# A change to a kernel

A Trainium2 kernel in Tile for eight cores. Each change is traced through the code before it is run; then its result is given, and at the end why.

## The inputs

From the reference program:

~~~python
kernel_name = 'mk_hybrid_d1_jaxref_r4_30c344'
~~~

The reference program's inputs, by name, type and shape, before any split over the cores:

~~~text
L0_attn_a_x: bfloat16 [16, 1024, 256]
L0_attn_a_log_Lam_real: bfloat16 [64]
L0_attn_a_Lam_imag: bfloat16 [64]
L0_attn_a_B_real: bfloat16 [64, 256]
L0_attn_a_B_imag: bfloat16 [64, 256]
L0_attn_a_C_real: bfloat16 [256, 64]
L0_attn_a_C_imag: bfloat16 [256, 64]
L0_attn_a_D: bfloat16 [256]
L0_attn_a_log_dt: bfloat16 [1]
L0_attn_a_W_out: bfloat16 [256, 256]
L0_attn_a_b_out: bfloat16 [256]
L0_attn_b_Wqkv: bfloat16 [256, 768]
L0_attn_b_bqkv: bfloat16 [768]
L0_attn_b_Wproj: bfloat16 [256, 256]
L0_attn_b_bproj: bfloat16 [256]
L0_ffn_cn_w1: bfloat16 [256, 256]
L0_ffn_cn_b1: bfloat16 [256]
L0_ffn_cn_w2: bfloat16 [256, 128]
L0_ffn_cn_b2: bfloat16 [128]
L0_ffn_cn_w3: bfloat16 [128, 64]
L0_ffn_cn_b3: bfloat16 [64]
L0_ffn_cn_w4: bfloat16 [64, 1]
L0_ffn_cn_b4: bfloat16 [1]
L0_ffn_gc_w1: bfloat16 [256, 128]
L0_ffn_gc_b1: bfloat16 [128]
L0_ffn_gc_w2: bfloat16 [128, 64]
L0_ffn_gc_b2: bfloat16 [64]
L0_ffn_gc_w3: bfloat16 [64, 1]
L0_ffn_gc_b3: bfloat16 [1]
L0_ffn_adaptive_range: bfloat16 [1]
~~~

## The kernel

This version passes the check below. Lines that stand in the diff are not repeated here, as marked.

~~~python
import math
from contextlib import ExitStack, nullcontext
import concourse.bass as bass
import concourse.tile as tile
from concourse import mybir
BF = mybir.dt.bfloat16
F32 = mybir.dt.float32
I32 = mybir.dt.int32
ALU = mybir.AluOpType
ACT = mybir.ActivationFunctionType
EPS = 1e-5
NB = 2
NBLK = 8
T = 1024
C = 256
def input_shard_spec():
    return {"L0_attn_a_x": (("core_a", "core_b", "hbm"), None, None)}
BANKS = [
    [(0, 0, 512, 0)],
    [(0, 512, 512, 0)],
    [(1, 128, 512, 0)],
    [(1, 640, 384, 0), (7, 896, 128, 384)],
    [(2, 256, 512, 0)],
    [(2, 768, 256, 0), (6, 768, 256, 256)],
    [(3, 384, 512, 0)],
    [(3, 896, 128, 0), (5, 640, 384, 128)],
    [(4, 512, 512, 0)],
]
DIAG = {0: 0, 2: 0, 4: 0, 6: 0, 8: 0, 3: 384, 5: 256, 7: 128}
def _locate(kb, qb):
    q = qb * 128
    for bank, segs in enumerate(BANKS):
        for k, q0, n, off in segs:
            if k == kb and q0 <= q < q0 + n:
                return bank, off + q - q0
    raise AssertionError
def kernel(tc: tile.TileContext, ins: dict, outs: list) -> None:
    nc = tc.nc
    out = outs[0]
    A = {k[len("L0_"):]: v[:] for k, v in ins.items()}
    es = ExitStack()
    with es:
        P1 = es.enter_context(tc.sbuf_pool(name="persist", bufs=1))
        W1 = es.enter_context(tc.sbuf_pool(name="work", bufs=1))
        W2 = es.enter_context(tc.sbuf_pool(name="ptiles", bufs=2))
# ... lines 46 to 68 stand in the diff
            return P1.tile(shape, dt, name=name, tag=name)
        dma = nc.sync.dma_start
        dmg = nc.gpsimd.dma_start
        V = nc.vector
        G = nc.gpsimd
        S = nc.scalar
        MM = nc.tensor.matmul
        xb = pt([128, NB, NBLK, C], BF, "xb")
        x_in = A["attn_a_x"].rearrange("b (n p) d -> b p n d", p=128)
        col = lambda ap: ap.unsqueeze(1)
        lam = pt([128, 4], BF, "lam")
        bri = pt([128, C], BF, "bri")
        S.dma_start(out=xb[:, 0, 0:4, :], in_=x_in[0][:, 0:4, :])
        for h in range(2):
            dma(out=lam[h * 64:h * 64 + 64, 1:2], in_=col(A["attn_a_Lam_imag"]))
        dma(out=lam[:, 2:3], in_=A["attn_a_log_dt"].partition_broadcast(128))
        S.dma_start(out=xb[:, 0, 4:8, :], in_=x_in[0][:, 4:8, :])
        for h in range(2):
            dma(out=lam[h * 64:h * 64 + 64, 0:1], in_=col(A["attn_a_log_Lam_real"]))
        dma(out=bri[0:64, :], in_=A["attn_a_B_real"][:, :])
        dma(out=bri[64:128, :], in_=A["attn_a_B_imag"][:, :])
        wo = pt([128, 2, C], BF, "wo")
        dma(out=wo[:], in_=A["attn_a_W_out"].rearrange("(c p) h -> p c h", p=128))
        cri = pt([128, 2, 128], BF, "cri")
        dma(out=cri[:, :, 0:64], in_=A["attn_a_C_real"].rearrange("(c p) n -> p c n", p=128))
        dma(out=cri[:, :, 64:128], in_=A["attn_a_C_imag"].rearrange("(c p) n -> p c n", p=128))
        dvec = pt([128, 2], BF, "dvec")
        dma(out=dvec[:], in_=A["attn_a_D"].rearrange("(c p) -> p c", p=128))
        bmat = pt([128, 2, C], BF, "bmat")
        V.memset(bmat[:], 0.0)
        dma(out=bmat[0:1, 0, :], in_=A["attn_a_b_out"].unsqueeze(0))
        dma(out=xb[:, 1], in_=x_in[1])
        ident = pt([128, 128], BF, "ident")
        V.memset(ident[:], 1.0)
        ang = W2.tile([128, 4, T], F32, name="ang", tag="ptile")
        iot, u, v, hs = (ang[:, i] for i in range(4))
        G.iota(iot, pattern=[[1, T]], base=0, channel_multiplier=0,
               allow_small_or_imprecise_dtypes=True)
        G.affine_select(out=ident[:], in_=ident[:], pattern=[[1, 128]], compare_op=ALU.is_equal,
                        fill=0.0, base=0, channel_multiplier=-1)
        w1 = pt([128, 2, C], BF, "w1")
        dma(out=w1[:], in_=A["ffn_cn_w1"].rearrange("(c p) n -> p c n", p=128))
        w2 = pt([128, 2, 128], BF, "w2")
        dma(out=w2[:], in_=A["ffn_cn_w2"].rearrange("(c p) n -> p c n", p=128))
        w3 = pt([128, 64], BF, "w3")
        dma(out=w3[:], in_=A["ffn_cn_w3"][:, :])
        w4c = pt([128, 2], BF, "w4c")
        bias = pt([128, 12], BF, "bias")
        dma(out=bias[:, 0:2], in_=A["ffn_cn_b1"].rearrange("(c p) -> p c", p=128))
        dma(out=bias[:, 2:3], in_=col(A["ffn_cn_b2"]))
        for h in range(2):
            dma(out=bias[h * 64:h * 64 + 64, 3:4], in_=col(A["ffn_cn_b3"]))
            dma(out=w4c[h * 64:h * 64 + 64, 0:1], in_=A["ffn_cn_w4"][:, :])
        dma(out=bias[:, 4:5], in_=A["ffn_cn_b4"].partition_broadcast(128))
        g1 = pt([128, 2, 128], BF, "g1")
        dma(out=g1[:], in_=A["ffn_gc_w1"].rearrange("(c p) n -> p c n", p=128))
        g2 = pt([128, 64], BF, "g2")
        dma(out=g2[:], in_=A["ffn_gc_w2"][:, :])
        dma(out=bias[:, 5:6], in_=col(A["ffn_gc_b1"]))
        dma(out=bias[0:64, 6:7], in_=col(A["ffn_gc_b2"]))
        dma(out=w4c[0:64, 1:2], in_=A["ffn_gc_w3"][:, :])
        dma(out=bias[:, 7:8], in_=A["ffn_gc_b3"].partition_broadcast(128))
        dma(out=bias[:, 8:9], in_=A["ffn_adaptive_range"].partition_broadcast(128))
        wqkv = pt([128, 2, 3, 16, 16], BF, "wqkv")
        dma(out=wqkv[:].rearrange("p c s j d -> p c (s j d)"),
            in_=A["attn_b_Wqkv"].rearrange("(c p) n -> p c n", p=128))
        wpj = pt([128, 2, C], BF, "wpj")
        dma(out=wpj[:], in_=A["attn_b_Wproj"].rearrange("(c p) n -> p c n", p=128))
        dma(out=bmat[0:1, 1, :], in_=A["attn_b_bproj"].unsqueeze(0))
        bq32 = pt([32, 2, 16], BF, "bq32")
        V.memset(bq32[:], 0.0)
        bview = A["attn_b_bqkv"].rearrange("(s j d) -> s d j", s=3, d=16)
        dma(out=bq32[0:16, 0, :], in_=bview[0])
        dma(out=bq32[16:32, 0, :], in_=bview[2])
        dma(out=bq32[0:16, 1, :], in_=bview[1])
        sgn = pt([128, 2], F32, "sgn")
        V.memset(sgn[0:64, 0:1], 1.0)
        V.memset(sgn[64:128, 0:1], -1.0)
        V.tensor_scalar(sgn[:, 1:2], sgn[:, 0:1], -1.0, None, op0=ALU.mult)
        ones = pt([128, 128], BF, "ones")
        V.memset(ones[:], 1.0)
        omean = pt([128, 1], BF, "omean")
# ... lines 151 to 161 stand in the diff
        S.activation(dt_, lf[:, 2:3], ACT.Exp)
        V.tensor_tensor(lf[:, 7:8], lf[:, 1:2], dt_, op=ALU.mult)
        MAGIC = 12582912.0
        I2P = 1.0 / (2 * math.pi)
        C1, C2 = 6.28125, 2 * math.pi - 6.28125
        C2a = float(round(C2 * 2 ** 19) / 2 ** 19)
        C3 = C2 - C2a
        V.tensor_scalar(lf[:, 8:9], lf[:, 7:8], I2P, MAGIC, op0=ALU.mult, op1=ALU.add)
        V.tensor_scalar(lf[:, 8:9], lf[:, 8:9], -MAGIC, None, op0=ALU.add)
        V.scalar_tensor_tensor(lf[:, 9:10], lf[:, 8:9], -C1, lf[:, 7:8], op0=ALU.mult, op1=ALU.add)
        V.scalar_tensor_tensor(lf[:, 9:10], lf[:, 8:9], -C2a, lf[:, 9:10], op0=ALU.mult, op1=ALU.add)
        V.scalar_tensor_tensor(lf[:, 9:10], lf[:, 8:9], -C3, lf[:, 9:10], op0=ALU.mult, op1=ALU.add)
        V.tensor_scalar(lf[:, 10:11], lf[:, 9:10], I2P, None, op0=ALU.mult)
        V.tensor_copy(lf[:, 0:1], lam[:, 0:1])
        S.activation(lf[:, 4:5], lf[:, 0:1], ACT.Exp)
        V.tensor_tensor(lf[:, 5:6], lf[:, 4:5], dt_, op=ALU.mult)
        S.activation(lf[:, 6:7], lf[:, 5:6], ACT.Exp, scale=-1.0)
        sinT = pt([128, T], BF, "sinT")
        cosT = pt([128, T], BF, "cosT")
        V.tensor_scalar(u, iot, lf[:, 10:11], None, op0=ALU.mult)
        V.tensor_scalar(v, u, MAGIC, -MAGIC, op0=ALU.add, op1=ALU.add)
        V.tensor_tensor(u, u, v, op=ALU.subtract)
# ... lines 184 to 190 stand in the diff
        V.tensor_scalar(ndt, dt_, -1.0, None, op0=ALU.mult)
        for c in range(2):
            ps = EP.small(BF)
            nc.tensor.transpose(ps[:, 0:128], bri[:, c * 128:(c + 1) * 128], ident[:])
            V.tensor_scalar(bT[:, c, :], ps[:, 0:128], dt_, None, op0=ALU.mult)
            V.tensor_scalar(bTs[:, c, 0:64], ps[:, 64:128], dt_, None, op0=ALU.mult)
            V.tensor_scalar(bTs[:, c, 64:128], ps[:, 0:64], ndt, None, op0=ALU.mult)
        V.tensor_scalar(cosT[:], v, -2.0, 1.0, op0=ALU.mult, op1=ALU.add)
        magT = lf[:, 6:7].to_broadcast([128, T])
        woT = pt([128, 2, C], BF, "woT")
        woD = pt([128, 2, C], BF, "woD")
        wAB = pt([128, 2, C], BF, "wAB")
        dv32 = pt([128, 2], F32, "dv32")
        ca = pt([128, 2, 128], BF, "ca")
        cb = pt([128, 2, 128], BF, "cb")
        def ssm_out_params(env):
            G.tensor_copy(dv32[:], dvec[:])
            G.tensor_copy(ca[:, :, 0:64], cri[:, :, 0:64])
            G.tensor_scalar(ca[:, :, 64:128], cri[:, :, 64:128], -1.0, None, op0=ALU.mult)
            G.tensor_scalar(cb[:, :, 0:64], cri[:, :, 64:128], -1.0, None, op0=ALU.mult)
            G.tensor_scalar(cb[:, :, 64:128], cri[:, :, 0:64], -1.0, None, op0=ALU.mult)
            for hc in range(2):
                ps = EP.small(BF)
                for oc in range(2):
                    nc.tensor.transpose(ps[:, oc * 128:(oc + 1) * 128], wo[:, oc, hc * 128:(hc + 1) * 128], ident[:])
                S.copy(woT[:, hc, :], ps[:, 0:256])
                S.activation(woD[:, hc, :], ps[:, 0:256], ACT.Copy, scale=dv32[:, hc:hc + 1])
            for i, cc in enumerate((ca, cb)):
                ps = EP.small()
                for hc in range(2):
                    MM(ps[:, 0:256], cc[:, hc, :], woT[:, hc, :], start=hc == 0, stop=hc == 1)
                S.copy(wAB[:, i, :], ps[:, 0:256])
        w4r = pt([128, 128], BF, "w4r")
        g3r = pt([64, 128], BF, "g3r")
        w4f = pt([128, 2], F32, "w4f")
        bf = pt([128, 12], F32, "bf")
        cB = bf[:, 9:10]
        spos = pt([128, 128], BF, "spos")
        sneg = pt([128, 128], BF, "sneg")
        qvw = pt([128, 2, 16, 32], BF, "qvw")
        kw = pt([128, 2, 16, 32], BF, "kw")
        bqk = pt([128, 2, 16], F32, "bqk")
        rep = pt([32, 128], BF, "rep")
        def ffn_params():
            G.tensor_scalar(w1[64:128, 1, :], w1[64:128, 1, :], -1.0, None, op0=ALU.mult)
            G.tensor_copy(w4f[:, 0:1], w4c[:, 0:1])
            G.tensor_copy(w4f[0:64, 1:2], w4c[0:64, 1:2])
            G.tensor_copy(bf[:, 0:6], bias[:, 0:6])
            G.tensor_copy(bf[0:64, 6:7], bias[0:64, 6:7])
            G.tensor_copy(bf[:, 7:9], bias[:, 7:9])
            G.tensor_scalar(bf[:, 4:5], bf[:, 4:5], 0.5, None, op0=ALU.mult)
            G.tensor_scalar(bf[:, 7:8], bf[:, 7:8], 0.5, None, op0=ALU.mult)
            G.tensor_scalar(cB, bf[:, 8:9], 0.3, None, op0=ALU.mult)
            V.tensor_scalar(w4r[:], ones[:], w4f[:, 0:1], None, op0=ALU.mult)
            V.tensor_scalar(g3r[:], ones[0:64, :], w4f[0:64, 1:2], None, op0=ALU.mult)
            V.tensor_scalar(spos[:], ident[:], sgn[:, 0:1], None, op0=ALU.mult)
            V.tensor_scalar(sneg[:], ident[:], sgn[:, 1:2], None, op0=ALU.mult)
        def att_params():
            G.memset(kw[:], 0.0)
            for c in range(2):
                G.tensor_copy(qvw[:, c, :, 0:16], wqkv[:, c, 0])
                G.tensor_copy(qvw[:, c, :, 16:32], wqkv[:, c, 2])
# ... lines 253 to 268 stand in the diff
            V.tensor_tensor(t[:, 2], st[:, :, 2], st[:, :, 5], op=ALU.add)
# ... lines 270 to 456 stand in the diff
                        for kb in range(NBLK):
                            nc.tensor.transpose(ps[:, kb * 128:(kb + 1) * 128],
# ... lines 459 to 468 stand in the diff
                    MM(ps[:, i * 512 + off:i * 512 + off + cnt],
                       kT[b][32 * g:32 * g + 16, hg, kb * 128:(kb + 1) * 128],
                       qvT[b][32 * g:32 * g + 16, hg, q0:q0 + cnt],
                       start=True, stop=True, tile_position=(32 * g, 0))
            pv = ptile[:, bank].rearrange("p i n -> p (i n)")
            with after("ffn1_1" if b == 0 else "att_0"):
                exp = S.activation(pv, ps[:], ACT.Exp, scale=0.25)
            if pair == 7 and bank == 8:
                last[f"att_{b}"] = exp
            if bank in DIAG:
                d = DIAG[bank]
                G.affine_select(out=ptile[:, bank, :, d:d + 128], in_=ptile[:, bank, :, d:d + 128],
                                pattern=[[0, 2], [1, 128]], compare_op=ALU.is_ge, fill=0.0,
                                base=0, channel_multiplier=-1)
        def pv_steps(env, b, pair, ptile, ysb):
            hg, gp = divmod(pair, 2)
            ps = env.small()
            ov = ps[:, 0:272].rearrange("p (i q e) -> p i q e", i=2, q=8)
            for i in range(2):
                for qb in range(NBLK):
                    for kb in range(qb + 1):
                        bank, off = _locate(kb, qb)
                        MM(ov[:, i, qb, :], ptile[:, bank, i, off:off + 128],
                           vaug[b][:, hg, kb, gp * 2 + i, :], start=kb == 0, stop=kb == qb)
                        yield
            rv = rr[:, b, pair, :].rearrange("p (i q) -> p i q", i=2)
            V.reciprocal(rv, ov[:, :, :, 16])
            h = hg * 4 + gp * 2
# ... lines 497 to 527 stand in the diff
                every = last["every"] = P1.tile([128, 8, NBLK, C], BF, name="every", tag="kq")
            with tc.collective(replica_groups=[list(range(8))], shared_outs=[every[:]], sems=1) as cc:
                (recv,) = cc.sems
                cc.remote_dma_broadcast_einops(every[:].rearrange("p r n d -> p r (n d)"), mine[:].rearrange("p n d -> p (n d)"),
                                               remote_sem=recv, repeat="R p f -> S p R f")
                cc.wait_inc(recv, 16, acquire=[every[:]])
            for r in range(8):
                eng = nc.sync if r % 2 else nc.scalar
                eng.dma_start(out=out[2 * r + b].rearrange("(n p) d -> p n d", p=128), in_=every[:, r])
        def weave(*gens):
            live = [[t, g] for t, g in gens]
            while live:
                e = min(live, key=lambda e: e[0])
                try:
                    e[0] += next(e[1])
# ... lines 543 to 567 stand in the diff
~~~

## The check

Each version is built for the chip and then run in the instruction-level simulator with its race detector on. The run must end, and the outputs must be finite and agree with the reference within bounds. A version can fail by a data race, a semaphore race, a deadlock, NaN or inf, wrong values, a read of memory that it has not written, or a refusal by the build. The simulator fills memory that was never written with NaN and refuses most reads of bytes that still belong to an earlier tile. Tile gives a tile its slot at its first write; tiles of one tag take their slots in the order in which the code first writes them, while other ready work may be reordered; a deadlock over slots is found when the kernel is built.

## Change 1, to the kernel above

~~~diff
--- before.py
+++ after.py
@@ -46,23 +46,23 @@
         PS = es.enter_context(tc.psum_pool(name="ps", bufs=1))
         count = [0]
         class Env:
-            def __init__(self, w, bigs, smalls):
-                self.w, self.bigs, self.smalls = w, bigs, smalls
+            def __init__(self, bigs, smalls):
+                self.bigs, self.smalls = bigs, smalls
                 self.nb = self.ns = 0
             def tile(self, shape, dt, bank):
                 count[0] += 1
                 nm = f"acc{count[0]}"
                 return PS.tile(shape, dt, name=nm, tag=nm, offset=bank * 2048)
-            def big(self):
+            def bank(self):
                 self.nb += 1
-                return self.tile([128, self.w], F32, self.bigs[self.nb % len(self.bigs)])
+                return self.tile([128, 512], F32, self.bigs[self.nb % len(self.bigs)])
+            def pair(self):
+                self.nb += 1
+                return self.tile([128, 1024], F32, self.bigs[self.nb % len(self.bigs)])
             def small(self, dt=F32):
                 self.ns += 1
                 return self.tile([128, 512 if dt == F32 else 1024], dt, self.smalls[self.ns % len(self.smalls)])
-        EP = Env(1024, [0, 2], [4])
-        EQ = Env(512, [5, 6], [7])
-        EA = Env(1024, [0, 2, 4], [6])
-        EB = Env(512, [7], [7])
+        EP = Env([0], [4, 5, 6, 7])
         def wt(shape, dt, name, b):
             return W1.tile(shape, dt, name=f"{name}_{b}", tag=f"{name}_{b}")
         def pt(shape, dt, name):
@@ -151,11 +151,11 @@
         V.memset(omean[:], 1.0 / 1024.0)
         negh = pt([128, NBLK], F32, "negh")
         V.memset(negh[:], -0.5)
-        def ln_stats(src, st, i0, i1):
-            for i in range(i0, i1):
-                V.bn_stats(st[:, i, :], src[:, i, :])
-        st0 = wt([128, NBLK, 6], F32, "bst", 0)
-        ln_stats(xb[:, 0], st0, 0, 4)
+        def ln_stats(src, st, hf):
+            for i in range(4):
+                V.bn_stats(st[:, i, :], src[:, hf * 4 + i, :])
+        st0 = [wt([128, 4, 6], F32, f"bst{h}", 0) for h in range(2)]
+        ln_stats(xb[:, 0], st0[0], 0)
         lf = pt([128, 16], F32, "lf")
         V.tensor_copy(lf[:, 1:3], lam[:, 1:3])
         dt_ = lf[:, 3:4]
@@ -184,7 +184,7 @@
         S.activation(hs, u, ACT.Sin, scale=3.1415925)
         S.activation(sinT[:], u, ACT.Sin, scale=6.2831845)
         S.activation(v, hs, ACT.Square)
-        ln_stats(xb[:, 0], st0, 4, 8)
+        ln_stats(xb[:, 0], st0[1], 1)
         bT = pt([128, 2, 128], BF, "bT")
         bTs = pt([128, 2, 128], BF, "bTs")
         ndt = lf[:, 11:12]
@@ -253,16 +253,18 @@
                 G.tensor_copy(kw[:, c, :, 0:16], wqkv[:, c, 1])
             for g in range(4):
                 G.tensor_copy(rep[:, 32 * g:32 * g + 32], ident[0:32, 0:32])
-            psb = EQ.small()
+            psb = EP.small()
             MM(psb[:, 0:32], rep[:], bq32[:].rearrange("p s j -> p (s j)"), start=True, stop=True)
             V.tensor_copy(bqk[:].rearrange("p s j -> p (s j)"), psb[:, 0:32])
             for b in range(NB):
                 G.memset(vaug[b][:, :, :, :, 16:17], 1.0)
-        def layernorm(src, b, eng="VG", st=None):
+        def layernorm(src, xn, b, hf, eng="VG", st=None):
+            n = 4
             if st is None:
-                st = wt([128, NBLK, 6], F32, "bst", b)
-                ln_stats(src, st, 0, NBLK)
-            t = wt([128, 8, NBLK], F32, "lnt", b)
+                st = wt([128, n, 6], F32, f"bst{hf}", b)
+                for i in range(n):
+                    V.bn_stats(st[:, i, :], src[:, hf * n + i, :])
+            t = wt([128, 8, n], F32, f"lnt{hf}", b)
             me, mo = st[:, :, 1], st[:, :, 4]
             V.tensor_tensor(t[:, 0], me, mo, op=ALU.subtract)
             V.tensor_tensor(t[:, 1], me, mo, op=ALU.add)
@@ -270,187 +272,199 @@
             V.tensor_tensor(t[:, 3], t[:, 0], t[:, 0], op=ALU.mult)
             V.scalar_tensor_tensor(t[:, 4], t[:, 3], 64.0, t[:, 2], op0=ALU.mult, op1=ALU.add)
             V.tensor_scalar(t[:, 4], t[:, 4], 1.0 / 256.0, EPS, op0=ALU.mult, op1=ALU.add)
-            G.tensor_tensor(t[:, 5], t[:, 4], negh[:], op=ALU.pow)
+            G.tensor_tensor(t[:, 5], t[:, 4], negh[:, 0:n], op=ALU.pow)
             V.scalar_tensor_tensor(t[:, 6], t[:, 1], -0.5, t[:, 5], op0=ALU.mult, op1=ALU.mult)
-            xn = wt([128, NBLK, C], BF, "xn", b)
-            for i in range(NBLK):
+            for i in range(n):
                 e = eng[i % len(eng)]
+                o, x = xn[:, hf * n + i, :], src[:, hf * n + i, :]
                 if e == "S":
-                    S.activation(xn[:, i, :], src[:, i, :], ACT.Identity, scale=t[:, 5, i:i + 1], bias=t[:, 6, i:i + 1])
+                    S.activation(o, x, ACT.Identity, scale=t[:, 5, i:i + 1], bias=t[:, 6, i:i + 1])
                 else:
-                    (V if e == "V" else G).tensor_scalar(xn[:, i, :], src[:, i, :], t[:, 5, i:i + 1], t[:, 6, i:i + 1],
+                    (V if e == "V" else G).tensor_scalar(o, x, t[:, 5, i:i + 1], t[:, 6, i:i + 1],
                                                          op0=ALU.mult, op1=ALU.add)
-            return xn
-        def transposed(env, xn, dst, signs=(None, None), act=False):
+        def transposed(env, xn, dst, hf, sign=None, act=False):
+            ps = env.small(BF)
             for c in range(2):
-                ps = env.small(BF)
-                for i in range(NBLK):
-                    nc.tensor.transpose(ps[:, i * 128:(i + 1) * 128], xn[:, i, c * 128:(c + 1) * 128], ident[:])
-                if signs[c] is not None:
-                    V.tensor_scalar(dst[:, c, :], ps[:], signs[c], None, op0=ALU.mult)
-                elif act:
-                    S.copy(dst[:, c, :], ps[:])
-                else:
-                    V.tensor_copy(dst[:, c, :], ps[:])
+                for i in range(4):
+                    nc.tensor.transpose(ps[:, c * 512 + i * 128:c * 512 + i * 128 + 128],
+                                        xn[:, hf * 4 + i, c * 128:(c + 1) * 128], ident[:])
+            d = dst[:, :, hf * 512:hf * 512 + 512]
+            if sign is not None:
+                V.tensor_copy(d[:, 0], ps[:, 0:512])
+                V.tensor_scalar(d[:, 1], ps[:, 512:1024], sign, None, op0=ALU.mult)
+            elif act:
+                S.copy(d, ps[:].rearrange("p (c t) -> p c t", c=2))
+            else:
+                V.tensor_copy(d, ps[:].rearrange("p (c t) -> p c t", c=2))
         xr = pt([128, NB, NBLK, C], F32, "xr")
         x3 = pt([128, NB, NBLK, C], F32, "x3")
-        def blocks(ap, t0, n):
-            return ap[:, t0 // 128:(t0 + n) // 128, :].rearrange("p n d -> p (n d)")
+        def blocks(ap, blk, n=2):
+            return ap[:, blk:blk + n, :].rearrange("p n d -> p (n d)")
         def ssm(env, b):
-            xn = layernorm(xb[:, b], b, eng="V" if b == 0 else "SG", st=st0 if b == 0 else None)
+            xn = wt([128, NBLK, C], BF, "xn", b)
             xT = wt([128, 2, T], BF, "xT", b)
-            transposed(env, xn, xT, act=b == 1)
-            v1 = wt([128, T], BF, "h2", b)
-            v2 = wt([128, T], BF, "th", b)
-            for t0 in range(0, T, env.w):
+            v1 = wt([128, T], BF, "h10", b)
+            v2 = wt([128, T], BF, "h11", b)
+            z = wt([128, T], BF, "ysb", b)
+            for hf in range(2):
+                layernorm(xb[:, b], xn, b, hf, eng="V" if b == 0 else "SG", st=st0[hf] if b == 0 else None)
+                transposed(env, xn, xT, hf, act=b == 1)
+            for hf in range(2):
+                sl = slice(hf * 512, hf * 512 + 512)
                 for w, tb, dst in ((bTs, sinT, v2), (bT, cosT, v1)):
-                    ps = env.big()
-                    for hf in range(env.w // 512):
-                        for c in range(2):
-                            MM(ps[:, hf * 512:hf * 512 + 512], w[:, c, :],
-                               xT[:, c, t0 + hf * 512:t0 + hf * 512 + 512], start=c == 0, stop=c == 1)
-                    V.tensor_tensor(dst[:, t0:t0 + env.w], ps[:], tb[:, t0:t0 + env.w], op=ALU.mult)
+                    ps = env.bank()
+                    for c in range(2):
+                        MM(ps[:], w[:, c, :], xT[:, c, sl], start=c == 0, stop=c == 1)
+                    V.tensor_tensor(dst[:, sl], ps[:], tb[:, sl], op=ALU.mult)
             if b == 0:
                 ssm_out_params(env)
-            z = wt([128, T], BF, "z", b)
-            p1 = wt([128, T], BF, "t1", b)
-            p2 = wt([128, T], BF, "t2", b)
-            for q in range(2):
-                sl = slice(q * 512, q * 512 + 512)
+            for hf in range(2):
+                sl = slice(hf * 512, hf * 512 + 512)
                 V.tensor_tensor(v1[:, sl], v1[:, sl], v2[:, sl], op=ALU.add)
-                V.tensor_tensor_scan(z[:, sl], magT[:, sl], v1[:, sl], 0.0 if q == 0 else z[:, 511:512],
+                V.tensor_tensor_scan(z[:, sl], magT[:, sl], v1[:, sl], 0.0 if hf == 0 else z[:, 511:512],
                                      op0=ALU.mult, op1=ALU.add)
-                V.tensor_tensor(p1[:, sl], z[:, sl], cosT[:, sl], op=ALU.mult)
-                V.tensor_tensor(p2[:, sl], z[:, sl], sinT[:, sl], op=ALU.mult)
-                for t0 in range(q * 512, q * 512 + 512, env.w // 2):
-                    ps = env.big()
-                    for i in range(env.w // 256):
-                        blk = t0 // 128 + i
-                        if blk * 128 >= T:
-                            break
+                V.tensor_tensor(v1[:, sl], z[:, sl], cosT[:, sl], op=ALU.mult)
+                V.tensor_tensor(v2[:, sl], z[:, sl], sinT[:, sl], op=ALU.mult)
+                for blk in range(hf * 4, hf * 4 + 4, 2):
+                    ps = env.bank()
+                    for i in range(2):
                         o = ps[:, i * 256:(i + 1) * 256]
-                        sb = slice(blk * 128, blk * 128 + 128)
+                        sb = slice((blk + i) * 128, (blk + i) * 128 + 128)
                         MM(o, ones[:], bmat[:, 0, :], start=True, stop=False)
-                        MM(o, ident[:], xb[:, b, blk, :], start=False, stop=False)
+                        MM(o, ident[:], xb[:, b, blk + i, :], start=False, stop=False)
                         MM(o, xT[:, 0, sb], woD[:, 0, :], start=False, stop=False)
                         MM(o, xT[:, 1, sb], woD[:, 1, :], start=False, stop=False)
-                        MM(o, p1[:, sb], wAB[:, 0, :], start=False, stop=False)
-                        MM(o, p2[:, sb], wAB[:, 1, :], start=False, stop=True)
-                    S.copy(blocks(xr[:, b], t0, env.w // 2), ps[:])
-        def ffn_norm(env, b, src):
-            xn = layernorm(src, b)
-            oq = wt([128, 2, T], BF, "oq", b)
-            transposed(env, xn, oq, (None, sgn[:, 0:1]))
-            ps = env.small()
-            for c in range(2):
-                for i in range(NBLK):
-                    MM(ps[:, c:c + 1], xn[:, i, c * 128:(c + 1) * 128], omean[:], start=i == 0, stop=i == NBLK - 1)
-            gm = wt([128, 2], BF, "gm", b)
-            V.tensor_copy(gm[:], ps[:, 0:2])
-            return oq, gm
+                        MM(o, v1[:, sb], wAB[:, 0, :], start=False, stop=False)
+                        MM(o, v2[:, sb], wAB[:, 1, :], start=False, stop=True)
+                    S.copy(blocks(xr[:, b], blk), ps[:])
         last = {}
         def after(key):
             return tc.issue_after(last[key].ins) if key in last else nullcontext()
-        def ffn_cycles(env, b, oq, gm, res, dst, name, wait=None):
-            def layer(lhs, rhs, dst, func, bias, scale=1.0, rows=False):
-                for t0 in range(0, T, env.w):
-                    ps = env.big()
-                    for hf in range(env.w // 512):
-                        cs = slice(t0 + hf * 512, t0 + hf * 512 + 512)
-                        o = ps[:, hf * 512:hf * 512 + 512]
-                        if rows:
-                            r = (t0 // 512 + hf) * 64
-                            MM(o, lhs[r:r + 64, :], rhs[r:r + 64, :], start=True, stop=True)
-                        else:
-                            for c in range(2):
-                                MM(o, lhs(c), rhs[:, c, cs], start=c == 0, stop=c == 1)
-                    with after(wait):
-                        r = S.activation(dst[:, t0:t0 + env.w], ps[:], func, bias=bias, scale=scale)
-                    yield 1.2
-                return r
-            def tiny(lhs, rhs, rows, func, bias, dst, scale=1.0):
-                ps = env.small()
+        class Ffn:
+            def __init__(self, env, b, res, dst, name, wait=None):
+                self.env, self.b, self.res, self.dst, self.name, self.wait = env, b, res, dst, name, wait
+                self.xn = wt([128, NBLK, C], BF, "xn", b)
+                self.oq = wt([128, 2, T], BF, "oq", b)
+                self.cA = None
+            def norm(self, hf):
+                layernorm(self.res, self.xn, self.b, hf)
+                transposed(self.env, self.xn, self.oq, hf, sign=sgn[:, 0:1])
+            def act(self, *args, **kw):
+                with after(self.wait):
+                    last[self.name] = S.activation(*args, **kw)
+            def tiny(self, lhs, rhs, rows, func, bias, dst, scale=1.0):
+                ps = self.env.bank()
                 for n, (l, r) in enumerate(zip(lhs, rhs)):
                     MM(ps[0:rows, 0:1], l, r, start=n == 0, stop=n == len(lhs) - 1)
-                with after(wait):
-                    S.activation(dst, ps[0:rows, 0:1], func, bias=bias, scale=scale)
-            for k in range(3):
-                h1 = wt([128, 2, T], BF, "h1", b)
-                for m in range(2):
-                    yield from layer(lambda c: w1[:, c, m * 128:(m + 1) * 128], oq, h1[:, m, :], ACT.Gelu, bf[:, m:m + 1])
-                if k == 0:
-                    ga = wt([128, 1], BF, "ga", b)
-                    tiny([g1[:, c, :] for c in range(2)], [gm[:, c:c + 1] for c in range(2)], 128, ACT.Gelu, bf[:, 5:6], ga[:])
-                h2 = wt([128, T], BF, "h2", b)
-                yield from layer(lambda c: w2[:, c, :], h1, h2, ACT.Gelu, bf[:, 2:3])
-                if k == 0:
-                    gb = wt([64, 1], BF, "gb", b)
-                    tiny([g2[:]], [ga[:]], 64, ACT.Gelu, bf[0:64, 6:7], gb[:])
-                ps = env.small()
-                for hf in range(2):
-                    MM(ps[hf * 64:hf * 64 + 64, :], w3[:], h2[:, hf * 512:hf * 512 + 512], start=True, stop=True)
-                h3 = wt([128, 512], BF, "h3", b)
-                S.activation(h3[:], ps[:], ACT.Gelu, bias=bf[:, 3:4])
-                yield 1.5
-                if k == 0:
-                    gt = wt([128, 4], F32, "gt", b)
-                    tiny([g3r[:]], [gb[:]], 128, ACT.Tanh, bf[:, 7:8], gt[:, 0:1], scale=0.5)
-                    V.tensor_tensor(gt[:, 1:2], gt[:, 0:1], bf[:, 8:9], op=ALU.mult)
-                    V.tensor_scalar(gt[:, 2:3], gt[:, 1:2], 0.7, 0.1, op0=ALU.mult, op1=ALU.add)
-                    cA = gt[:, 2:3]
-                th = wt([128, T], BF, "th", b)
-                last[name] = yield from layer(w4r, h3, th, ACT.Tanh, bf[:, 4:5], scale=0.5, rows=True)
-                t1 = wt([128, T], BF, "t1", b)
-                t2 = wt([128, T], BF, "t2", b)
-                for hf in range(2):
-                    sl = slice(hf * 512, hf * 512 + 512)
-                    V.tensor_scalar(th[:, sl], th[:, sl], cB, cA, op0=ALU.mult, op1=ALU.add)
-                    V.tensor_tensor(t1[:, sl], th[:, sl], oq[:, 1, sl], op=ALU.mult)
-                    V.tensor_tensor(t2[:, sl], th[:, sl], oq[:, 0, sl], op=ALU.mult)
+                self.act(dst, ps[0:rows, 0:1], func, bias=bias, scale=scale)
+            def glob(self):
+                b = self.b
+                ps = self.env.bank()
+                for c in range(2):
+                    for i in range(NBLK):
+                        MM(ps[:, c:c + 1], self.xn[:, i, c * 128:(c + 1) * 128], omean[:],
+                           start=i == 0, stop=i == NBLK - 1)
+                gm = wt([128, 2], BF, "gm", b)
+                V.tensor_copy(gm[:], ps[:, 0:2])
+                ga = wt([128, 1], BF, "ga", b)
+                self.tiny([g1[:, c, :] for c in range(2)], [gm[:, c:c + 1] for c in range(2)], 128,
+                          ACT.Gelu, bf[:, 5:6], ga[:])
+                yield 0.5
+                gb = wt([64, 1], BF, "gb", b)
+                self.tiny([g2[:]], [ga[:]], 64, ACT.Gelu, bf[0:64, 6:7], gb[:])
+                yield 0.5
+                gt = wt([128, 4], F32, "gt", b)
+                self.tiny([g3r[:]], [gb[:]], 128, ACT.Tanh, bf[:, 7:8], gt[:, 0:1], scale=0.5)
+                V.tensor_tensor(gt[:, 1:2], gt[:, 0:1], bf[:, 8:9], op=ALU.mult)
+                V.tensor_scalar(gt[:, 2:3], gt[:, 1:2], 0.7, 0.1, op0=ALU.mult, op1=ALU.add)
+                self.cA = gt[:, 2:3]
+                yield 0.5
+            def half(self, hf):
+                b, env, oq = self.b, self.env, self.oq
+                sl = slice(hf * 512, hf * 512 + 512)
+                o_, q_ = oq[:, 0, sl], oq[:, 1, sl]
+                for k in range(3):
+                    h1 = wt([128, 2, 512], BF, f"h1{hf}", b)
+                    for m in range(2):
+                        ps = env.bank()
+                        for c in range(2):
+                            MM(ps[:], w1[:, c, m * 128:(m + 1) * 128], oq[:, c, sl], start=c == 0, stop=c == 1)
+                        self.act(h1[:, m, :], ps[:], ACT.Gelu, bias=bf[:, m:m + 1])
+                        yield 0.8
+                    ps = env.bank()
+                    for c in range(2):
+                        MM(ps[:], w2[:, c, :], h1[:, c, :], start=c == 0, stop=c == 1)
+                    h2 = wt([128, 512], BF, f"h2{hf}", b)
+                    self.act(h2[:], ps[:], ACT.Gelu, bias=bf[:, 2:3])
+                    yield 1.4
+                    ps = env.bank()
+                    for i in range(2):
+                        MM(ps[i * 64:i * 64 + 64, 0:256], w3[:], h2[:, i * 256:i * 256 + 256], start=True, stop=True)
+                    h3 = wt([128, 256], BF, f"h3{hf}", b)
+                    self.act(h3[:], ps[:, 0:256], ACT.Gelu, bias=bf[:, 3:4])
+                    yield 1.0
+                    ps = env.bank()
+                    for i in range(2):
+                        MM(ps[:, i * 256:i * 256 + 256], w4r[i * 64:i * 64 + 64, :], h3[i * 64:i * 64 + 64, :],
+                           start=True, stop=True)
+                    th = wt([128, 512], BF, f"th{hf}", b)
+                    self.act(th[:], ps[:], ACT.Tanh, bias=bf[:, 4:5], scale=0.5)
+                    yield 1.2
+                    t1 = wt([128, 512], BF, f"t1{hf}", b)
+                    t2 = wt([128, 512], BF, f"t2{hf}", b)
+                    assert self.cA is not None
+                    V.tensor_scalar(th[:], th[:], cB, self.cA, op0=ALU.mult, op1=ALU.add)
+                    V.tensor_tensor(t1[:], th[:], q_, op=ALU.mult)
+                    V.tensor_tensor(t2[:], th[:], o_, op=ALU.mult)
                     if k < 2:
-                        V.tensor_tensor(oq[:, 0, sl], oq[:, 0, sl], t1[:, sl], op=ALU.add)
-                        V.tensor_tensor(oq[:, 1, sl], oq[:, 1, sl], t2[:, sl], op=ALU.subtract)
+                        V.tensor_tensor(o_, o_, t1[:], op=ALU.add)
+                        V.tensor_tensor(q_, q_, t2[:], op=ALU.subtract)
                     else:
-                        for t0 in range(hf * 512, hf * 512 + 512, env.w // 2):
-                            ps = env.big()
-                            for i in range(env.w // 256):
-                                blk = t0 // 128 + i
-                                sb = slice(blk * 128, blk * 128 + 128)
+                        for j in range(2):
+                            ps = env.bank()
+                            for i in range(2):
+                                lo = (j * 2 + i) * 128
+                                sb = slice(lo, lo + 128)
                                 o = ps[:, i * 256:i * 256 + 128]
-                                MM(o, oq[:, 0, sb], ident[:], start=True, stop=False)
+                                MM(o, o_[:, sb], ident[:], start=True, stop=False)
                                 MM(o, t1[:, sb], ident[:], start=False, stop=True)
                                 o = ps[:, i * 256 + 128:i * 256 + 256]
-                                MM(o, oq[:, 1, sb], spos[:], start=True, stop=False)
+                                MM(o, q_[:, sb], spos[:], start=True, stop=False)
                                 MM(o, t2[:, sb], sneg[:], start=False, stop=True)
-                            n = env.w // 2
-                            V.tensor_tensor(blocks(dst, t0, n), ps[:], blocks(res, t0, n), op=ALU.add)
-                    yield 1.7
+                            blk = hf * 4 + j * 2
+                            V.tensor_tensor(blocks(self.dst, blk), ps[:], blocks(self.res, blk), op=ALU.add)
+                    yield 1.8
         kq = P1.tile([128, 2, NB, 4, T], BF, name="kq", tag="kq")
         kT = [kq[:, 0, b] for b in range(NB)]
         qvT = [kq[:, 1, b] for b in range(NB)]
         vaug = [pt([128, 4, NBLK, 4, 17], BF, f"vaug{b}") for b in range(NB)]
         rr = pt([128, NB, 8, 16], F32, "rr")
         def qkv(env, b):
-            xn = layernorm(xr[:, b], b)
+            xn = wt([128, NBLK, C], BF, "xn", b)
             xT = wt([128, 2, T], BF, "xT", b)
-            transposed(env, xn, xT)
+            for hf in range(2):
+                layernorm(xr[:, b], xn, b, hf)
+                yield 7
+                transposed(env, xn, xT, hf)
+                yield 1
             xg = xT[:].rearrange("p c (h g t) -> p c h g t", h=4, g=4)
-            nj = env.w // 256
             for s, (w, dst) in enumerate(((qvw, qvT[b]), (kw, kT[b]))):
                 dv = dst.rearrange("p h (t j) -> p j h t", j=16)
-                for jj in range(16 // nj):
-                    ps = env.big()
-                    for j in range(nj):
+                for jj in range(8):
+                    ps = env.bank()
+                    for j in range(2):
                         for c in range(2):
                             for g in range(4):
-                                MM(ps[32 * g:32 * g + 32, j * 256:(j + 1) * 256], w[:, c, jj * nj + j, :],
+                                MM(ps[32 * g:32 * g + 32, j * 256:(j + 1) * 256], w[:, c, jj * 2 + j, :],
                                    xg[:, c, :, g, :], start=c == 0, stop=c == 1,
                                    tile_position=(0, 32 * g))
-                    js = slice(jj * nj, jj * nj + nj)
-                    V.tensor_tensor(dv[:, js], ps[:].rearrange("p (j h t) -> p j h t", j=nj, h=4),
-                                    bqk[:, s, js].unsqueeze(2).unsqueeze(3).to_broadcast([128, nj, 4, 64]),
+                        if j == 0:
+                            yield 1
+                    js = slice(jj * 2, jj * 2 + 2)
+                    V.tensor_tensor(dv[:, js], ps[:].rearrange("p (j h t) -> p j h t", j=2, h=4),
+                                    bqk[:, s, js].unsqueeze(2).unsqueeze(3).to_broadcast([128, 2, 4, 64]),
                                     op=ALU.add)
-                    yield 0.6 * nj
+                    yield 2
                 if s == 0:
                     for hg in range(4):
                         ps = env.small(BF)
@@ -459,10 +473,10 @@
                                                 qvT[b][:, hg, kb * 128:(kb + 1) * 128], ident[:])
                         V.tensor_copy(vaug[b][:, hg, :, :, 0:16],
                                       ps[:].rearrange("p (k g r) -> p k g r", k=NBLK, g=4)[:, :, :, 16:32])
-                        yield 1.5
+                        yield 2
         def att_scores(env, b, pair, bank, ptile):
             hg, gp = divmod(pair, 2)
-            ps = env.big()
+            ps = env.pair()
             for n, (kb, q0, cnt, off) in enumerate(BANKS[bank]):
                 for i in range(2):
                     g = gp * 2 + i
@@ -497,31 +511,40 @@
             yv = ysb[:, :, h * 16:h * 16 + 32].rearrange("p q (i d) -> p i q d", i=2)
             V.tensor_tensor(yv, ov[:, :, :, 0:16], rv.unsqueeze(3).to_broadcast([128, 2, 8, 16]), op=ALU.mult)
             yield
-        def attention(env, b, ysb):
+        def attention(env, b, ysb, side):
             prev = None
-            for pair in range(8):
-                ptile = W2.tile([128, 9, 2, 512], BF, name="ptile", tag="ptile")
-                for bank in range(9):
-                    att_scores(env, b, pair, bank, ptile)
-                    if prev is not None:
-                        for _ in range(9):
-                            next(prev, None)
-                prev = pv_steps(env, b, pair, ptile, ysb)
-            for _ in prev:
-                pass
+            wait = 2
+            with tc.manual_schedule(engines={mybir.EngineType.PE}):
+                for pair in range(8):
+                    ptile = W2.tile([128, 9, 2, 512], BF, name="ptile", tag="ptile")
+                    for bank in range(9):
+                        att_scores(env, b, pair, bank, ptile)
+                        if prev is not None and bank >= 2:
+                            for _ in range(11):
+                                next(prev, None)
+                        wait -= 1
+                        if wait <= 0:
+                            wait = next(side, 1000)
+                    prev = pv_steps(env, b, pair, ptile, ysb)
+                for _ in side:
+                    pass
+                for _ in prev:
+                    pass
         def proj(env, b, ysb):
             yT = wt([128, 2, T], BF, "xT", b)
-            transposed(env, ysb, yT)
-            n = env.w // 2
-            for t0 in range(0, T, n):
-                ps = env.big()
-                for i in range(n // 128):
+            for hf in range(2):
+                transposed(env, ysb, yT, hf)
+                yield 2
+            for blk in range(0, NBLK, 2):
+                ps = env.bank()
+                for i in range(2):
                     o = ps[:, i * 256:(i + 1) * 256]
-                    sl = slice(t0 + i * 128, t0 + i * 128 + 128)
+                    sl = slice((blk + i) * 128, (blk + i) * 128 + 128)
                     MM(o, ones[:], bmat[:, 1, :], start=True, stop=False)
                     MM(o, yT[:, 0, sl], wpj[:, 0, :], start=False, stop=False)
                     MM(o, yT[:, 1, sl], wpj[:, 1, :], start=False, stop=True)
-                V.tensor_tensor(blocks(x3[:, b], t0, n), ps[:], blocks(xr[:, b], t0, n), op=ALU.add)
+                V.tensor_tensor(blocks(x3[:, b], blk), ps[:], blocks(xr[:, b], blk), op=ALU.add)
+                yield 3
         def gather(b, mine):
             every = last.get("every")
             if every is None:
@@ -543,25 +566,42 @@
                 except StopIteration:
                     live.remove(e)
         def run(gen):
-            weave((0.0, gen))
-        ssm(EP, 0)
+            for _ in gen:
+                pass
+        EF = [Env([0, 1, 2], [6]), Env([3, 4, 5], [7])]
+        EA = Env([0, 2, 4], [6])
+        EB = Env([7], [7])
+        ssm(EF[0], 0)
         ffn_params()
-        s0 = ffn_norm(EP, 0, xr[:, 0])
-        run(ffn_cycles(EP, 0, *s0, xr[:, 0], xr[:, 0], "ffn1_0"))
-        ssm(EQ, 1)
+        f = Ffn(EF[0], 0, xr[:, 0], xr[:, 0], "ffn1_0")
+        f.norm(0)
+        f.norm(1)
+        weave((3.0, f.glob()), (0.0, f.half(0)), (2.5, f.half(1)))
+        ssm(EF[1], 1)
         att_params()
-        s1 = ffn_norm(EQ, 1, xr[:, 1])
-        weave((0.0, ffn_cycles(EQ, 1, *s1, xr[:, 1], xr[:, 1], "ffn1_1")), (0.0, qkv(EP, 0)))
+        f = Ffn(EF[1], 1, xr[:, 1], xr[:, 1], "ffn1_1")
+        f.norm(0)
+        f.norm(1)
+        weave((3.0, f.glob()), (0.0, f.half(0)), (2.5, f.half(1)))
+        run(qkv(EF[0], 0))
         ysb = [wt([128, NBLK, C], BF, "ysb", b) for b in range(NB)]
-        attention(EA, 0, ysb[0])
-        run(qkv(EB, 1))
-        attention(EA, 1, ysb[1])
-        proj(EB, 0, ysb[0])
-        s0 = ffn_norm(EB, 0, x3[:, 0])
-        proj(EQ, 1, ysb[1])
-        s1 = ffn_norm(EQ, 1, x3[:, 1])
-        mine = [wt([128, NBLK, C], BF, "ysb", b) for b in range(NB)]
-        weave((0.0, ffn_cycles(EP, 0, *s0, x3[:, 0], mine[0], "ffn2_0", "att_1")),
-              (6.0, ffn_cycles(EQ, 1, *s1, x3[:, 1], mine[1], "ffn2_1", "att_1")))
+        attention(EA, 0, ysb[0], qkv(EB, 1))
+        f0 = Ffn(EF[0], 0, x3[:, 0], ysb[0], "ffn2_0", "att_1")
+        def tail0():
+            yield from proj(EB, 0, ysb[0])
+            f0.env = EB
+            for hf in range(2):
+                layernorm(f0.res, f0.xn, 0, hf)
+                yield 7
+                transposed(EB, f0.xn, f0.oq, hf, sign=sgn[:, 0:1])
+                yield 2
+            f0.env = EF[0]
+        attention(EA, 1, ysb[1], tail0())
+        run(proj(EF[1], 1, ysb[1]))
+        f1 = Ffn(EF[1], 1, x3[:, 1], ysb[1], "ffn2_1", "att_1")
+        f1.norm(0)
+        f1.norm(1)
+        weave((3.0, f0.glob()), (0.0, f0.half(0)), (2.5, f0.half(1)),
+              (11.0, f1.glob()), (8.0, f1.half(0)), (10.5, f1.half(1)))
         for b in range(NB):
-            gather(b, mine[b])
+            gather(b, ysb[b])
~~~

### Trace

1. Hunks in order.
 - Env: `big` splits into `bank` (512 F32, one bank) and `pair` (1024 F32, two banks). EP becomes `Env([0], [4, 5, 6, 7])`.
 - Statistics: `ln_stats` works per half. Tags `bst0`, `bst1`, `lnt0`, `lnt1` replace the whole-T tags.
 - `att_params` takes its PSUM from EP.
 - `layernorm` and `transposed` work on four blocks at a time.
 - `ssm`: `v1`, `v2` use tags `h10`, `h11`; `z` uses tag `ysb`; p1 and p2 overwrite v1 and v2.
 - FFN becomes class `Ffn` with `norm`, `glob`, `half`. Each layer is 512 columns in one bank, and the h3 layer packs 2 × 256 columns.
 - `qkv` and `proj` become generators with more yields.
 - `attention` gains a `side` generator and `tc.manual_schedule` for PE.
 - Driver: EF, EA, EB; `ysb[b]` is the FFN output that `gather` reads.

2. Normalisation. `st0[h]` is [128,4,6]; `ln_stats(xb[:, 0], st0[0], 0)` reads blocks 0..3 and `st0[1], 1` reads 4..7, into rows 0..3 of each. `negh[:, 0:n]` is [128,4], matching `t[:, 5]`. Output goes to `xn[:, hf * n + i, :]`. Both halves are written before `glob` reads `xn` for i in 0..7, since `f.norm(0)` and `f.norm(1)` (or the loop in `tail0`) precede the weave. Nothing is unwritten.

3. `transposed`. The BF small tile is 1024 × 2 = 2048 bytes, one bank. Slots c*512 + i*128 end at 1024, and `d` is [128,2,512]. The read shapes match in all three branches.

4. Does the assertion on `self.cA` fire? `glob` starts at 3.0 and its three calls fall at 3.0, 3.5, 4.0; the third sets `cA`. `half(0)` runs at 0, 0.8, 1.6, 3.0, 4.0 and reaches the assert at 5.2. `half(1)` gets there at 7.7. In the last weave, `f1.glob` finishes at 12.0 and `f1.half(0)` asserts at 13.2. The assertion holds.

5. Aliased tags. `z` (2 KiB) and `ysb` (4 KiB) share `ysb_b`; `z` is finished in `ssm`, long before `yv` writes ysb. `h10` is [128,T] BF in ssm and [128,2,512] later, both 2 KiB. In `ssm`, `V.tensor_tensor(v1[:, sl], z[:, sl], cosT...)` overwrites v1 after the scan of the same slice has read it, and the tracked dependency orders that. The scan's seed `z[:, 511:512]` stays, as z is not overwritten. The work pool shrinks: the z, t1 and t2 columns go from 2 KiB each to none or 1 KiB halves.

6. ptile release under fixed PE order. `pv_steps` yields 72 times in the kb loop (2 × 36) and once more, 73 calls. `attention` makes 11 calls at banks 2..8, 77 in all. So pair p−1 is fully consumed during pair p, before pair p+1's first exp wants that slot of two. The last pair is drained by `for _ in prev`. No slot cycle is seen.

7. Side work. First `wait` is 2, so `next(side)` comes after bank 1 of pair 0. qkv's yields total 16 + 48 + 8 = 72, and what is left is drained before `prev`. EB uses bank 7 only, EA pairs 0-1, 2-3, 4-5, small 6: no overlap. `tail0` reads ysb[0], complete after attention 0.

8. Accumulation groups. In `glob`, column 0 finishes its eight matmuls before column 1's start clears bits. In the final combine, each 128-column group closes before the next opens. `qkv` starts per quadrant at c == 0, with j = 0 closed before j = 1 opens. Bits are safe.

9. The h3-to-output layer: `MM(ps[:, i * 256:i * 256 + 256], w4r[i * 64:i * 64 + 64, :], h3[i * 64:i * 64 + 64, :], start=True, stop=True)`. Contraction is over 64 rows. For i = 0 the operands start at partition 0, row tile 0; for i = 1 at partition 64, row tile 64. The outputs are columns 0..255 and 256..511 of one `env.bank()` tile: bytes 0..1023 and 1024..2047 of one 2 KiB bank, partitions 0..127.

10. Did the removed code do that too? In `layer(..., rows=True)`, `r = (t0 // 512 + hf) * 64` went to `ps[:, hf * 512:hf * 512 + 512]`. With w = 1024 the two rows fell 2048 bytes apart, in separate banks; with w = 512 they fell in separate tiles whose banks rotate 5, 6. `att_scores` also separates its row groups by `i * 512`, one bank each. So one bank receiving two row tiles is new here.

11. Is there an order between those two matmuls? Both read h3 and w4r, both ready after the same activation, and they are adjacent on PE; neither depends on the other. The Trainium skill's PSUM page states that different row tiles may not access one PSUM bank at the same time, that software must synchronise them, and that such writes raised the collision error at four or more columns. Here there are 256. Its TensorE page says matmuls with distinct row groups run concurrently, starts about 4 ns apart. Start and end order on PE is not exclusion. Tile leaves two instructions of PE to queue order only, which does not suffice across row tiles.

12. The neighbouring 64-row cases. The h3 matmul writes `ps[i * 64:i * 64 + 64, 0:256]` from 128-row operands: different column tiles and disjoint quadrants, which is allowed. `tiny` with g3r or g2 issues one matmul per tile. The fault is confined to w4r, and recurs for each k, half and b.

13. Weighing. Slots, shapes, cA and aliasing close. The w4r pair is unordered on every schedule: two row tiles writing one bank together, first in FFN 1 of batch 0. What remains uncertain is whether the detector models this PE-against-PE conflict. Forecast: a PSUM bank conflict, reported as a data race.

Verdict before the run: it fails with a data race (chance of passing: 36 in 100).

### Result

The version failed with a data race.

~~~text
concourse.bass_interp.WorkerRaceCondition: Worker process crashed during simulation: 1 (exit code 1), 2 (exit code 1), 3 (exit code 1), 4 (exit code 1), 5 (exit code 1), 6 (exit code 1), 7 (exit code 1), 8 (exit code 1)
Worker 1 raised bass_rust.PsumBankConflict: PSUM bank conflict (core 0): PE WRITE(acc29_535) and the earlier PE WRITE(acc29_535) both use PSUM bank 1, partitions 0-31, and nothing orders them: the earlier instruction is PE instruction #276 and engine PE is only synchronized with PE instructions through #260. PSUM collision: two Tensor Engine matmuls from different row tiles (stationary operands at SBUF partitions 0 and 64, tiling mode 64x128) write the same PSUM bank quadrant (partitions 0-127 and 0-127) without ordering. The PE array runs different row tiles of one tiling mode concurrently; o [cut]
Prior Instruction I-536 :  PE Matmult wait:S[Activation_88]>=25 out=[dt.float32@acc29_535_set:[[512, 128], [1, 256]]] in=[dt.bfloat16@h30_0_519_set:[[256, 64], [1, 256]], dt.bfloat16@w4r_230_set:[[128, 64], [1, 128]]] start_tensor_calc=True stop_tensor_calc=True tile_size=(64, 128) tile_position=(0, 0) ldweights=False  layer=timed_kernel
Current Instruction I-537 :  PE Matmult out=[dt.float32@acc29_535_set+256:[[512, 128], [1, 256]]] in=[dt.bfloat16@h30_0_519_set+16384:[[256, 64], [1, 256]], dt.bfloat16@w4r_230_set+8192:[[128, 64], [1, 128]]] start_tensor_calc=True stop_tensor_calc=True tile_size=(64, 128) tile_position=(64, 0) ldweights=False  update:S[PE_88]+=2 layer=timed_kernel
Prior Instruction Traceback:
File "kernel.py", line 579, in kernel
weave((3.0, f.glob()), (0.0, f.half(0)), (2.5, f.half(1)))
File "kernel.py", line 565, in weave
e[0] += next(e[1])
File "kernel.py", line 408, in half
MM(ps[:, i * 256:i * 256 + 256], w4r[i * 64:i * 
~~~

## Trying a fix

Steps 9 to 11 found this fault: the conflict on acc29_535 in bank 1 is between I-536 and I-537, the `w4r` matmuls from row tiles 0 and 64. Separate `env.bank()` tiles, each with its own Tanh read, keep the half-width layout and put the row tiles in different banks.

~~~diff
--- before.py
+++ after.py
@@ -404,10 +404,10 @@
                     self.act(h3[:], ps[:, 0:256], ACT.Gelu, bias=bf[:, 3:4])
                     yield 1.0
-                    ps = env.bank()
+                    th = wt([128, 512], BF, f"th{hf}", b)
                     for i in range(2):
-                        MM(ps[:, i * 256:i * 256 + 256], w4r[i * 64:i * 64 + 64, :], h3[i * 64:i * 64 + 64, :],
+                        ps = env.bank()
+                        MM(ps[:, 0:256], w4r[i * 64:i * 64 + 64, :], h3[i * 64:i * 64 + 64, :],
                            start=True, stop=True)
-                    th = wt([128, 512], BF, f"th{hf}", b)
-                    self.act(th[:], ps[:], ACT.Tanh, bias=bf[:, 4:5], scale=0.5)
+                        self.act(th[:, i * 256:i * 256 + 256], ps[:, 0:256], ACT.Tanh, bias=bf[:, 4:5], scale=0.5)
                     yield 1.2
                     t1 = wt([128, 512], BF, f"t1{hf}", b)
~~~

Consecutive `env.bank()` calls rotate over three banks in both EF environments, so the two row tiles never share a bank. A later tile on either bank waits for its Tanh read. The two reads fill `th` columns 0..255 and 256..511, every one of 512, and no new PSUM bank is needed. The remaining risk is a fault that the early stop hid, chiefly in the fixed PE order of attention and its side work. Chance of passing: 77 in 100.

The patched version passed the check.

The run confirms the cause and shows no second fault behind it; the patched version was not run on a chip. The patch cures the fault: the row tiles no longer share a bank, and no order was added between the two matmuls. It gives up the single Tanh over 512 columns for two of 256, and each pass takes one more turn of the three-bank rotation.

## Why change 1 failed

The deciding rule is on the Trainium skill's PSUM page: different row tiles must not write one bank at the same time, and software must order them. Before the change, `layer(..., rows=True)` put its two row tiles 512 columns apart, in two banks, or in separate tiles.

A chip would be harmed too: that page records error 1004 for such writes at four or more fp32 columns per matmul.

The trace in hindsight. The forecast was right, by the real cause. Steps 9 to 11 decided it. The result settles step 13's doubt whether the detector models a PE-against-PE conflict; it does.

Step 1 lets `qkv` become a generator, but it already was one; only `proj` becomes one.

To carry over. When a change narrows PSUM tiles to one bank, check every pair of matmuls whose operands start in different row groups: different row tiles of one tiling mode must not write the same bank quadrant without an order between the writes.
